# A change to a kernel

A Trainium2 kernel in Tile for eight cores. Each change is traced through the code before it is run; then its result is given, and at the end why.

## The inputs

From the reference program:

~~~python
kernel_name = 'mk_seq_preln_d2_jaxref_r4_ba83b3'
~~~

The reference program's inputs, by name, type and shape, before any split over the cores:

~~~text
L0_attn_x: bfloat16 [8, 512, 256]
L0_attn_Wq: bfloat16 [256, 256]
L0_attn_Aq: bfloat16 [256, 8]
L0_attn_Bq: bfloat16 [8, 256]
L0_attn_Wk: bfloat16 [256, 256]
L0_attn_Ak: bfloat16 [256, 8]
L0_attn_Bk: bfloat16 [8, 256]
L0_attn_Wv: bfloat16 [256, 256]
L0_attn_Av: bfloat16 [256, 8]
L0_attn_Bv: bfloat16 [8, 256]
L0_attn_Wp: bfloat16 [256, 256]
L0_ffn_gate_w: bfloat16 [8, 256]
L0_ffn_gate_bank: bfloat16 [8, 256, 512]
L0_ffn_up_bank: bfloat16 [8, 256, 512]
L0_ffn_down_bank: bfloat16 [8, 512, 256]
L1_attn_W_in: bfloat16 [3072, 256]
L1_attn_b_in: bfloat16 [3072]
L1_attn_W_out: bfloat16 [256, 1024]
L1_attn_b_out: bfloat16 [256]
L1_ffn_w_gate: bfloat16 [704, 256]
L1_ffn_w_up: bfloat16 [704, 256]
L1_ffn_w_down: bfloat16 [256, 704]
~~~

## The kernel

This version passes the check below.

~~~python
import numpy as np
from concourse import mybir
F32 = mybir.dt.float32
BF16 = mybir.dt.bfloat16
AF = mybir.ActivationFunctionType
ALU = mybir.AluOpType
AX = mybir.AxisListType
U16 = mybir.dt.uint16
T = 512
NT = 4
D = 256
GR = 128
Z_LO, Z_HI = 1e-25, 1e25
NE, NO = 8, 3
NSLOT = GR * (NE + NO)
ALL8 = ("core_a", "core_b", "hbm")
def input_shard_spec():
    return {
        "L0_attn_x": (ALL8, None, None),
        "L1_attn_W_in": (ALL8, None),
        "L1_attn_W_out": (None, ALL8),
        "L1_ffn_w_gate": (ALL8, None),
        "L1_ffn_w_up": (ALL8, None),
        "L1_ffn_w_down": (ALL8, None),
    }
def _bf16_split(v, n):
    import ml_dtypes
    parts, rest = [], np.asarray(v, np.float64)
    for _ in range(n):
        p = rest.astype(np.float32).astype(ml_dtypes.bfloat16)
        parts.append(p)
        rest = rest - p.astype(np.float64)
    return parts
def _consts():
    import ml_dtypes
    bf = ml_dtypes.bfloat16
    start = 2.0 ** (-(2.0 ** (-(np.log2(16) - 3))))
    slopes = np.array([start * start**i for i in range(16)])
    kaug = np.zeros((128, 4, T), bf)
    qaug = np.zeros((128, 1), np.float32)
    j = np.arange(T)
    for h in range(16):
        g, p = divmod(h, 4)
        parts = _bf16_split(-slopes[h] * j, 3)
        for r in range(3):
            kaug[32 * p + 16 + r, g, :] = parts[r]
    for p in range(4):
        qaug[32 * p + 16 : 32 * p + 19, 0] = 1.0
    f = np.arange(32, dtype=np.float32) / 31.0
    theta = (10000.0**f).astype(np.float32)
    pos = np.arange(T, dtype=np.float32)[None, :] / theta[:, None]
    cos = np.tile(np.cos(pos), (4, 1)).astype(bf)
    sn = np.sin(pos)
    sin = np.concatenate([sn, -sn, sn, -sn], 0).astype(bf)
    ident = np.eye(128).astype(bf)
    mask = (np.arange(128)[None, :] >= np.arange(128)[:, None]).astype(bf)
    tri = (np.arange(128)[None, :] > np.arange(128)[:, None]).astype(bf)
    identf = np.eye(128).astype(np.float32)
    mneg = np.where(np.arange(128)[None, :] > np.arange(128)[:, None], -1e30, 0.0).astype(bf)
    iota = np.tile(np.arange(GR * NE, dtype=np.uint16)[None, :], (128, 1))
    pidx = (np.arange(128)[:, None] + 128 * np.arange(NE)[None, :]).astype(np.float32)
    low = np.zeros((8, 8), np.float32)
    low[np.arange(8)[:, None] > np.arange(8)[None, :]] = 1.0
    sml = np.zeros((128, 88), np.float32)
    sml[:, 0:8] = np.arange(8, 0, -1)
    sml[:, 8:16] = GR * np.arange(8)
    sml[:, 16:80] = low.reshape(1, 64)
    sml[:, 80:88] = np.arange(8)
    cbf = np.concatenate([ident, mask, tri, mneg], 1)
    cs = np.concatenate([cos, sin], 1)
    cf = np.concatenate([qaug, pidx, sml, np.full((128, 4), -0.5, np.float32)], 1)
    return dict(cbf=cbf, cs=cs, cf=cf, identf=identf, iota=iota, kaug=kaug)
def kernel(tc, ins, outs):
    nc = tc.nc
    C = {k: nc.inline_tensor(v, name="cst_" + k) for k, v in _consts().items()}
    with tc.sbuf_pool(name="flags", bufs=1) as FP:
        rcs = FP.tile([128, 2, NT, 16], F32, name="rcs")
        flags = FP.tile([1, 8, 16], BF16, name="flags")
        bad = FP.tile([1, 1], F32, name="bad")
        badi = FP.tile([1, 1], mybir.dt.int32, name="badi")
        _body(tc, ins, outs[0], C, (rcs, flags, FP))
        nc.vector.tensor_reduce(out=bad[:], in_=flags[:].rearrange("p r f -> p (r f)"), axis=AX.X, op=ALU.max)
        nc.vector.tensor_copy(out=badi[:], in_=bad[:])
        rv = nc.values_load(badi[0:1, 0:1], min_val=0, max_val=1)
        with tc.If(rv > 0):
            _body(tc, ins, outs[0], C, None)
def _body(tc, ins, out, C, guard):
    import contextlib
    from concourse import bass
    nc = tc.nc
    with contextlib.ExitStack() as es:
        P1 = es.enter_context(tc.sbuf_pool(name="p1", bufs=1))
        W2 = es.enter_context(tc.sbuf_pool(name="w2", bufs=2))
        W4 = es.enter_context(tc.sbuf_pool(name="w4", bufs=5))
        PB = es.enter_context(tc.psum_pool(name="pb", bufs=2))
        PS = es.enter_context(tc.psum_pool(name="ps", bufs=1))
        p0cm = tc.sbuf_pool(name="p0", bufs=1)
        P0 = p0cm.__enter__()
        def big(dt=F32, n=1024):
            return PB.tile([128, n], dt, name="pbig", tag="pbig")
        flip = [0]
        def small(shape=(128, 512), dt=F32, tag="C"):
            if tag == "C":
                flip[0] ^= 1
                tag = "C%d" % flip[0]
            return PS.tile(list(shape), dt, name="ps" + tag, tag=tag)
        def cload(name, shape, dt, eng, pool=P1):
            t = pool.tile(shape, dt, name="c_" + name)
            eng.dma_start(out=t[:], in_=C[name][:])
            return t
        def sync_dep(a, b):
            tc.add_manual_dep(a.ins, b.ins.name, mybir.DependencyInfo(mybir.DependencyClass.Sync, mybir.DependencyReason.DATA), reason="order")
        warm = P0.tile([128, 1], F32, name="warm")
        nc.gpsimd.memset(warm[:], 1.0)
        nc.gpsimd.tensor_tensor(out=warm[:], in0=warm[:], in1=warm[:], op=ALU.pow)
        cbf = P1.tile([128, 4, 128], BF16, name="cbf")
        nc.scalar.dma_start(out=cbf[:].rearrange("p a b -> p (a b)"), in_=C["cbf"][:])
        ident, mask, tri, mneg = (cbf[:, i, :] for i in range(4))
        xb = P0.tile([128, NT, D], BF16, name="xb")
        nc.sync.dma_start(out=xb[:], in_=ins["L0_attn_x"][0].rearrange("(t p) d -> p t d", p=128))
        wnat = {n: P0.tile([128, 2, D], BF16, name="wnat" + n) for n in "qkv"}
        anat = P0.tile([128, 3, 2, 8], BF16, name="anat")
        bnat = P0.tile([8, 3, D], BF16, name="bnat")
        def ldw(n, eng):
            eng.dma_start(out=wnat[n][:], in_=ins["L0_attn_W" + n][:, :].rearrange("(c p) d -> p c d", p=128))
        def lda(n, eng):
            eng.dma_start(out=anat[:, "qkv".index(n)], in_=ins["L0_attn_A" + n][:, :].rearrange("(c p) r -> p c r", p=128))
            eng.dma_start(out=bnat[:, "qkv".index(n)], in_=ins["L0_attn_B" + n][:, :])
        ldw("q", nc.scalar)
        lda("q", nc.sync)
        lda("k", nc.sync)
        ldw("k", nc.sync)
        lda("v", nc.scalar)
        ldw("v", nc.scalar)
        cf = P1.tile([128, 101], F32, name="cf")
        nc.sync.dma_start(out=cf[:], in_=C["cf"][:])
        qaug, pidx, sml, mhalf = cf[:, 0:1], cf[:, 1:9], cf[:, 9:97], cf[:, 97:101]
        kaug = cload("kaug", [128, 4, T], BF16, nc.sync, P0)
        wp = P0.tile([128, 2, D], BF16, name="wp")
        nc.sync.dma_start(out=wp[:], in_=ins["L0_attn_Wp"][:, :].rearrange("(c p) d -> p c d", p=128))
        gw = P0.tile([8, D], BF16, name="gw")
        nc.sync.dma_start(out=gw[:], in_=ins["L0_ffn_gate_w"][:, :])
        win_s = P0.tile([128, 3, D], BF16, name="win_s")
        nc.sync.dma_start(out=win_s[:], in_=ins["L1_attn_W_in"][:, :].rearrange("(c p) d -> p c d", p=128))
        wo_s = P0.tile([128, 2, 128], BF16, name="wo_s")
        nc.sync.dma_start(out=wo_s[:], in_=ins["L1_attn_W_out"][:, :].rearrange("(c p) d -> p c d", p=128))
        NF = 512 + 704
        fw = P0.tile([88, NF], BF16, name="fw")
        bqk = P1.tile([24, 128], BF16, name="bqk")
        bo = P1.tile([1, D], BF16, name="bo")
        cs = P1.tile([128, 2 * T], BF16, name="cs")
        bT = P1.tile([128, 16], F32, name="bT")
        bvT = P1.tile([128, 8], BF16, name="bvT")
        crow = P1.tile([1, D], BF16, name="crow")
        cosT, sinT = cs[:, 0:T], cs[:, T : 2 * T]
        ones = P1.tile([128, 128], BF16, name="ones")
        nc.vector.memset(ones[:], 1.0)
        gball = P1.tile([128, 8, 2, 512], BF16, name="gball", tag="m0")
        uball = P1.tile([128, 8, 2, 512], BF16, name="uball", tag="m1")
        dball = P1.tile([128, 8, 4, D], BF16, name="dball", tag="m2")
        x = P1.tile([128, NT, D], F32, name="x")
        def ln_tile(t, tag):
            st = W2.tile([128, 6], F32, name="st", tag="st" + tag)
            mv = W2.tile([128, 2], F32, name="mv", tag="mv" + tag)
            nc.vector.bn_stats(out=st[:], in_=x[:, t, :])
            nc.vector.bn_aggr(out=mv[:], in_=st[:])
            rs = W2.tile([128, 1], F32, name="rs", tag="rs" + tag)
            nc.vector.tensor_scalar_add(rs[:], mv[:, 1:2], 1e-5)
            rstd = W2.tile([128, 1], F32, name="rstd", tag="rstd" + tag)
            nc.gpsimd.tensor_tensor(out=rstd[:], in0=rs[:], in1=mhalf[:, 0:1], op=ALU.pow)
            return mv, rstd
        def normalize(dst, t, tag, src=None):
            mv, rstd = ln_tile(t, tag)
            return nc.vector.tensor_scalar(out=dst, in0=x[:, t, :] if src is None else src, scalar1=mv[:, 0:1], scalar2=rstd[:, 0:1], op0=ALU.subtract, op1=ALU.mult)
        def transposed(dst, src, eng, tag="C"):
            pt = small((128, 2, 128), BF16, tag)
            for c in range(2):
                nc.tensor.transpose(pt[:, c, :], src[:, c * 128 : c * 128 + 128], ident)
            if eng is nc.scalar:
                return nc.scalar.copy(out=dst, in_=pt[:])
            return eng.tensor_copy(out=dst, in_=pt[:])
        wqk = {n: P0.tile([128, 2, 16, 32], BF16, name="wT" + n) for n in "qk"}
        for n in "qk":
            nc.gpsimd.memset(wqk[n][:], 0.0)
        wvT = P0.tile([128, 2, D], BF16, name="wTv")
        xn = P0.tile([128, NT, D], BF16, name="xn", tag="xn")
        xT0 = P0.tile([128, 2, T], BF16, name="xT", tag="xT")
        st = P0.tile([128, NT, 6], F32, name="st0")
        mv = P0.tile([128, NT, 2], F32, name="mv0")
        rs = P0.tile([128, NT], F32, name="rs0")
        rstd = P0.tile([128, NT], F32, name="rstd0")
        for t in range(NT):
            nc.vector.bn_stats(out=st[:, t, :], in_=xb[:, t, :])
        for t in range(NT):
            nc.vector.bn_aggr(out=mv[:, t, :], in_=st[:, t, :])
        nc.vector.tensor_scalar_add(rs[:], mv[:, :, 1], 1e-5)
        nc.gpsimd.tensor_tensor(out=rstd[:], in0=rs[:], in1=mhalf, op=ALU.pow)
        va = P0.tile([128, NT, 16, 17], BF16, name="va")
        nc.gpsimd.memset(va[:], 1.0)
        aT = P0.tile([8, 3, D], BF16, name="aT")
        pa = small((8, 3, D), BF16)
        for n in range(3):
            for c in range(2):
                nc.tensor.transpose(pa[:, n, c * 128 : (c + 1) * 128], anat[:, n, c, :], ident)
        nc.vector.tensor_scalar_mul(aT[:], pa[:], 2.0)
        for ni, n in enumerate("qkv"):
            pw = small((128, 2, D), tag="AB"[ni] if ni < 2 else "C")
            for kc in range(2):
                for oc in range(2):
                    nc.tensor.matmul(pw[:, kc, oc * 128 : oc * 128 + 128], lhsT=wnat[n][:, oc, kc * 128 : kc * 128 + 128], rhs=ident, start=kc + oc == 0, stop=False)
            for kc in range(2):
                nc.tensor.matmul(pw[:, kc, :], lhsT=bnat[:, ni, kc * 128 : kc * 128 + 128], rhs=aT[:, ni, :], start=False, stop=kc == 1)
            if n == "v":
                nc.scalar.copy(out=wvT[:], in_=pw[:])
            else:
                for kc in range(2):
                    (nc.scalar.copy if kc else nc.vector.tensor_copy)(out=wqk[n][:, kc, :, 0:16], in_=pw[:, kc, :].rearrange("p (h e) -> p h e", e=16))
        for t in range(NT):
            nc.vector.tensor_scalar(out=xn[:, t, :], in0=xb[:, t, :], scalar1=mv[:, t, 0:1], scalar2=rstd[:, t : t + 1], op0=ALU.subtract, op1=ALU.mult)
            last = transposed(xT0[:, :, t * 128 : t * 128 + 128], xn[:, t, :], nc.scalar if t % 2 else nc.vector)
        def rcp(layer, t, h, n):
            if guard is None:
                return W2.tile([128, n], F32, name="rc%d" % n)[:]
            return guard[0][:, layer, t, h : h + n]
        NPAIR = (4, 2, 1, 1)
        def attn_tile(t, score, score_nat, pv, scale, mask_eng):
            w = (t + 1) * 128
            if guard is None:
                for pr in range(8):
                    for i in range(2):
                        ps = big()
                        score_nat(ps[:, 0:w], i, pr)
                        nc.tensor.matmul(ps[:, t * 128 : w], lhsT=ident, rhs=mneg, start=False, stop=True)
                        nm = W2.tile([128, 1], F32, name="nm")
                        nc.vector.tensor_reduce(out=nm[:], in_=ps[:, 0:w], axis=AX.X, op=ALU.max)
                        nc.vector.tensor_scalar_mul(nm[:], nm[:], -scale)
                        pn = W4.tile([128, 2, 512], BF16, name="pn", tag="pt")
                        nc.scalar.activation(out=pn[:, 0, 0:w], in_=ps[:, 0:w], func=AF.Exp, scale=scale, bias=nm[:, 0:1])
                        pT = small((128, 4, 128), BF16)
                        for kb in range(t + 1):
                            nc.tensor.transpose(pT[:, kb, :], pn[:, 0, kb * 128 : kb * 128 + 128], ident)
                        nc.vector.tensor_copy(out=pn[:, 1, 0:w], in_=pT[:, 0 : t + 1, :].rearrange("p k q -> p (k q)"))
                        pv(pr, i, [(kb, pn[:, 1, kb * 128 : kb * 128 + 128]) for kb in range(t + 1)])
                return
            for u in range(8 // NPAIR[t]):
                prs = range(u * NPAIR[t], (u + 1) * NPAIR[t])
                ps = big()
                for pi, pr in enumerate(prs):
                    for kb in range(t + 1):
                        for i in range(2):
                            o = i * 512 + pi * w + kb * 128
                            pm = mask_eng is None and kb == t
                            if pm:
                                nc.tensor.matmul(ps[:, o : o + 128], lhsT=mneg, rhs=ident, start=True, stop=False)
                            score(ps[:, o : o + 128], i, pr, kb, not pm)
                pt = W4.tile([128, 2, 512], BF16, name="pt", tag="pt")
                tot = NPAIR[t] * w
                nc.scalar.activation(out=pt[:, :, 0:tot], in_=ps[:].rearrange("p (i n) -> p i n", i=2)[:, :, 0:tot], func=AF.Exp, scale=scale)
                if mask_eng is not None:
                    dg = pt[:, :, 0:tot].rearrange("p i (a n) -> p i a n", n=w)[:, :, :, t * 128 : w]
                    mb = mask.unsqueeze(1).unsqueeze(1).broadcast_to([128, 2, NPAIR[t], 128])
                    mask_eng.tensor_tensor(out=dg, in0=dg, in1=mb, op=ALU.mult)
                for pi, pr in enumerate(prs):
                    for i in range(2):
                        pv(pr, i, [(kb, pt[:, i, pi * w + kb * 128 : pi * w + kb * 128 + 128]) for kb in range(t + 1)])
        qT = P0.tile([128, 4, T], BF16, name="qT")
        kT = P0.tile([128, 4, T], BF16, name="kT")
        for g in range(4):
            pq = small()
            for kc in range(2):
                nc.tensor.matmul(pq[:], lhsT=wqk["q"][:, kc, 4 * g : 4 * g + 4, :].rearrange("p h e -> p (h e)"), rhs=xT0[:, kc, :], start=kc == 0, stop=kc == 1)
            nc.scalar.activation(out=qT[:, g, :], in_=pq[:], func=AF.Identity, bias=qaug[:, 0:1], scale=0.25)
            pk = small()
            for kc in range(2):
                nc.tensor.matmul(pk[:], lhsT=wqk["k"][:, kc, 4 * g : 4 * g + 4, :].rearrange("p h e -> p (h e)"), rhs=xT0[:, kc, :], start=kc == 0, stop=kc == 1)
            nc.vector.tensor_tensor(out=kT[:, g, :], in0=pk[:], in1=kaug[:, g, :], op=ALU.add)
        for t in range(NT):
            pv_ = small((128, D))
            for kc in range(2):
                nc.tensor.matmul(pv_[:], lhsT=xT0[:, kc, t * 128 : t * 128 + 128], rhs=wvT[:, kc, :], start=kc == 0, stop=kc == 1)
            nc.vector.tensor_copy(out=va[:, t, :, 0:16], in_=pv_[:].rearrange("p (h e) -> p h e", e=16))
        wpT = P0.tile([128, 2, D], BF16, name="wpT")
        pp = small((128, 2, D), BF16)
        for g in range(2):
            for c in range(2):
                nc.tensor.transpose(pp[:, g, c * 128 : c * 128 + 128], wp[:, c, g * 128 : g * 128 + 128], ident)
        nc.scalar.copy(out=wpT[:], in_=pp[:])
        gwT = P1.tile([128, 2, 8], BF16, name="gwT")
        pg = small((128, 2, 8), BF16)
        for c in range(2):
            nc.tensor.transpose(pg[:, c, :], gw[:, c * 128 : c * 128 + 128], ident[0:8, 0:8])
        nc.vector.tensor_copy(out=gwT[:], in_=pg[:])
        nc.gpsimd.tensor_copy(out=x[:], in_=xb[:])
        nc.gpsimd.memset(fw[:, 512:1216], 1.0)
        def after(i_):
            sync_dep(i_, last)
        identf = P0.tile([128, 128], F32, name="identf")
        iota = P0.tile([128, GR * NE], U16, name="iota")
        after(nc.sync.dma_start(out=identf[:], in_=C["identf"][:]))
        after(nc.sync.dma_start(out=iota[:], in_=C["iota"][:]))
        for e in range(0, 8, 2):
            for d_, nm in ((gball, "gate"), (uball, "up"), (dball, "down")):
                after(nc.sync.dma_start(out=d_[:, e : e + 2], in_=ins["L0_ffn_%s_bank" % nm][e : e + 2].rearrange("e (c p) h -> p e c h", p=128)))
        after(nc.sync.dma_start(out=fw[:, 0:256], in_=ins["L1_ffn_w_gate"][:, :]))
        after(nc.sync.dma_start(out=fw[:, 256:512], in_=ins["L1_ffn_w_up"][:, :]))
        after(nc.sync.dma_start(out=fw[0:32, 512:1216], in_=ins["L1_ffn_w_down"][:, :]))
        after(nc.sync.dma_start(out=cs[:], in_=C["cs"][:]))
        after(nc.sync.dma_start(out=bqk[:], in_=ins["L1_attn_b_in"][:].rearrange("(c p) -> c p", p=128)))
        after(nc.sync.dma_start(out=bo[:], in_=ins["L1_attn_b_out"][:].unsqueeze(0)))
        pay_a = [P0.tile([128, 384], BF16, name="pay_a%d" % kc) for kc in range(2)]
        pay_o = P0.tile([128, D], BF16, name="pay_o")
        pay_g = P0.tile([128, 2, 2, 88], BF16, name="pay_g")
        pay_d = P0.tile([88, 8, 32], BF16, name="pay_d")
        ev_a = [P1.tile([128, 8, 384], BF16, name="ev_a%d" % kc) for kc in range(2)]
        ev_o = P1.tile([128, 8, D], BF16, name="ev_o")
        ev_g = P1.tile([128, 8, 2, 2, 88], BF16, name="ev_g")
        ev_d = P1.tile([88, 8, 8, 32], BF16, name="ev_d")
        def quant(dst, src, parts, ncol, pool, tag, meng, segs, gate):
            nb = ncol // 16
            blk = lambda a: a.rearrange("p (b e) -> p b e", e=16)
            sc = pool.tile([parts, nb], F32, name="qsc", tag=tag + "sc")
            sync_dep(nc.vector.tensor_reduce(out=sc[:], in_=blk(src), axis=AX.X, op=ALU.max, apply_absolute_value=True), gate)
            nc.vector.tensor_scalar(out=sc[:], in0=sc[:], scalar1=1.0 / 6.0, scalar2=1e-12, op0=ALU.mult, op1=ALU.max)
            ri = pool.tile([parts, nb], F32, name="qri", tag=tag + "ri")
            nc.vector.reciprocal(ri[:], sc[:])
            nc.vector.tensor_scalar(out=ri[:], in0=ri[:], scalar1=1.0 - 2.0**-22, scalar2=None, op0=ALU.mult)
            xs = pool.tile([parts, ncol], F32, name="qx", tag=tag + "x")
            meng.tensor_tensor(out=blk(xs[:]), in0=blk(src), in1=ri[:].unsqueeze(2).broadcast_to([parts, nb, 16]), op=ALU.mult)
            cc = pool.tile([parts, ncol], F32, name="qc", tag=tag + "c")
            nc.scalar.activation(out=cc[:], in_=xs[:], func=AF.Abs, scale=float(2**22))
            xr = pool.tile([parts, ncol], F32, name="qr", tag=tag + "r")
            nc.vector.scalar_tensor_tensor(out=xr[:], in0=cc[:], scalar=float(2**22), in1=xs[:], op0=ALU.max, op1=ALU.add)
            nc.vector.scalar_tensor_tensor(out=xs[:], in0=cc[:], scalar=float(2**22), in1=xr[:], op0=ALU.max, op1=ALU.subtract, reverse1=True)
            b0 = 0
            for n_ in segs:
                sb_ = slice(b0, b0 + n_)
                meng.tensor_tensor(out=dst[:, b0 * 16 : b0 * 16 + n_ * 16].rearrange("p (e b) -> p b e", b=n_), in0=blk(xs[:])[:, sb_], in1=sc[:, sb_].unsqueeze(2).broadcast_to([parts, n_, 16]), op=ALU.mult)
                b0 += n_
        def fquant(dst, src, nb, tag, meng):
            n = nb * 16
            eb = lambda a: a.rearrange("p (e b) -> p e b", b=nb)
            bc = lambda a: a.unsqueeze(1).broadcast_to([128, 16, nb])
            am = F3.tile([128, nb], F32, name="am", tag=tag + "am")
            nc.vector.tensor_reduce(out=am[:], in_=src.rearrange("p (e b) -> p b e", b=nb), axis=AX.X, op=ALU.max, apply_absolute_value=True)
            sc = F3.tile([128, nb], BF16, name="sc", tag=tag + "sc")
            nc.vector.tensor_scalar(out=sc[:], in0=am[:], scalar1=1.0 / 6.0, scalar2=1e-12, op0=ALU.mult, op1=ALU.max)
            ri = F3.tile([128, nb], BF16, name="ri", tag=tag + "ri")
            with nc.allow_low_precision("block scales in bf16"):
                nc.vector.reciprocal(ri[:], sc[:])
            xs = F3.tile([128, n], BF16, name="xs", tag=tag + "xs")
            nc.vector.tensor_tensor(out=eb(xs[:]), in0=eb(src), in1=bc(ri[:]), op=ALU.mult)
            cu = F3.tile([128, n], U16, name="cu", tag=tag + "cu")
            nc.vector.tensor_scalar(out=cu[:], in0=xs[:].bitcast(U16), scalar1=0x7F80, scalar2=0x0040, op0=ALU.bitwise_and, op1=ALU.bitwise_or)
            nc.vector.tensor_scalar(out=cu[:], in0=cu[:], scalar1=float(0x3FC0), scalar2=float(0x300), op0=ALU.max, op1=ALU.add)
            cb_ = cu[:].bitcast(BF16)
            nc.vector.tensor_tensor(out=xs[:], in0=xs[:], in1=cb_, op=ALU.add)
            nc.vector.tensor_tensor(out=xs[:], in0=xs[:], in1=cb_, op=ALU.subtract)
            meng.tensor_tensor(out=eb(dst), in0=eb(xs[:]), in1=bc(sc[:]), op=ALU.mult)
        def prep_attn_weights():
            for kc in range(2):
                pw = small((128, 384), BF16, "B")
                for c in range(3):
                    nc.tensor.transpose(pw[:, c * 128 : c * 128 + 128], win_s[:, c, kc * 128 : kc * 128 + 128], ident)
                nc.vector.tensor_copy(out=pay_a[kc][:], in_=pw[:])
            pw = small((128, D), BF16, "B")
            for c in range(2):
                nc.tensor.transpose(pw[:, c * 128 : c * 128 + 128], wo_s[:, c, :], ident)
            nc.vector.tensor_copy(out=pay_o[:], in_=pw[:])
            with tc.collective(replica_groups=[list(range(8))], shared_outs=[ev_a[0][:], ev_a[1][:], ev_o[:]], sems=1) as cc:
                (recv,) = cc.sems
                for dst, src in ((ev_a[0][:], pay_a[0][:]), (ev_a[1][:], pay_a[1][:]), (ev_o[:], pay_o[:])):
                    cc.remote_dma_broadcast_einops(dst, src, remote_sem=recv, repeat="R p f -> S p R f")
                cc.wait_inc(recv, 48, acquire=[ev_a[0][:], ev_a[1][:], ev_o[:]])
        def prep_ffn_weights(routed):
            fq = P0.tile([88, NF], BF16, name="fq")
            quant(fq[:], fw[:], 88, NF, P0, "wq", nc.gpsimd, (16, 16, 44), routed)
            pw = small((128, 4, 88), BF16, "B")
            for m in range(2):
                for kc in range(2):
                    nc.tensor.transpose(pw[:, 2 * m + kc, :], fq[:, m * 256 + kc * 128 : m * 256 + kc * 128 + 128], ident[0:88, 0:88])
            nc.vector.tensor_copy(out=pay_g[:].rearrange("p m c f -> p (m c) f"), in_=pw[:])
            pw = small((88, 8, 32), BF16, "B")
            for c in range(8):
                nc.tensor.transpose(pw[:, c, :], fq[0:32, 512 + c * 88 : 512 + c * 88 + 88], ident[0:32, 0:32])
            nc.vector.tensor_copy(out=pay_d[:], in_=pw[:])
            with tc.collective(replica_groups=[list(range(8))], shared_outs=[ev_g[:], ev_d[:]], sems=1) as cc:
                (recv,) = cc.sems
                fl = lambda t, s: t[:].rearrange(s)
                cc.remote_dma_broadcast_einops(fl(ev_g, "p r m c f -> p r (m c f)"), fl(pay_g, "p m c f -> p (m c f)"), remote_sem=recv, repeat="R p f -> S p R f")
                cc.remote_dma_broadcast_einops(fl(ev_d, "p r m c -> p r (m c)"), fl(pay_d, "p m c -> p (m c)"), remote_sem=recv, repeat="R p f -> S p R f")
                cc.wait_inc(recv, 32, acquire=[ev_g[:], ev_d[:]])
        xT1 = P0.tile([128, 2, T], BF16, name="xT1", tag="xT1")
        xn1 = P0.tile([128, NT, D], BF16, name="xn1", tag="xn1")
        pl = P0.tile([128, NT, 8], F32, name="lg")
        ots = []
        for t in range(NT):
            po = small((128, 16, 17), tag="A")
            def score(ap, i, pr, kb, first, t=t):
                g, p = pr % 4, 32 * (2 * (pr // 4) + i)
                nc.tensor.matmul(ap, lhsT=kT[p : p + 32, g, kb * 128 : kb * 128 + 128], rhs=qT[p : p + 32, g, t * 128 : t * 128 + 128], start=True, stop=True)
            def score_nat(ap, i, pr, t=t):
                g, p = pr % 4, 32 * (2 * (pr // 4) + i)
                nc.tensor.matmul(ap, lhsT=qT[p : p + 32, g, t * 128 : t * 128 + 128], rhs=kT[p : p + 32, g, 0 : (t + 1) * 128], start=True, stop=False)
            def pv(pr, i, blocks, po=po):
                h = 4 * (pr % 4) + 2 * (pr // 4) + i
                for kb, b in blocks:
                    nc.tensor.matmul(po[:, h, :], lhsT=b, rhs=va[:, kb, h, :], start=kb == 0, stop=kb == len(blocks) - 1)
            attn_tile(t, score, score_nat, pv, 1.0, nc.vector)
            rc = rcp(0, t, 0, 16)
            nc.vector.reciprocal(rc, po[:, :, 16])
            ot = W4.tile([128, D], BF16, name="ot", tag="ot0")
            ots.append(ot)
            nc.vector.tensor_tensor(out=ot[:].rearrange("p (h e) -> p h e", e=16), in0=po[:, :, 0:16], in1=rc.unsqueeze(2).broadcast_to([128, 16, 16]), op=ALU.mult)
        for t in range(NT):
            ot = ots[t]
            oT = W2.tile([128, 2, 128], BF16, name="oT")
            transposed(oT[:], ot[:], nc.vector)
            py = small((128, D))
            for c in range(2):
                nc.tensor.matmul(py[:], lhsT=oT[:, c, :], rhs=wpT[:, c, :], start=c == 0, stop=c == 1)
            nc.vector.tensor_tensor(out=x[:, t, :], in0=x[:, t, :], in1=py[:], op=ALU.add)
            normalize(xn1[:, t, :], t, "b")
            transposed(xT1[:, :, t * 128 : t * 128 + 128], xn1[:, t, :], nc.vector)
            pg = small((128, 8))
            for kc in range(2):
                nc.tensor.matmul(pg[:], lhsT=xT1[:, kc, t * 128 : t * 128 + 128], rhs=gwT[:, kc, :], start=kc == 0, stop=kc == 1)
            nc.vector.tensor_copy(out=pl[:, t, :], in_=pg[:])
        prep_attn_weights()
        b48 = lambda a: a.unsqueeze(2).broadcast_to([128, NT, 8])
        mx = P1.tile([128, NT], F32, name="mx")
        wt = P1.tile([128, NT, 8], F32, name="wt")
        oh = P1.tile([128, NT, 8], BF16, name="oh")
        nc.vector.tensor_reduce(out=mx[:], in_=pl[:], axis=AX.X, op=ALU.max)
        nc.vector.tensor_tensor(out=wt[:], in0=pl[:], in1=b48(mx[:]), op=ALU.is_ge)
        nc.vector.tensor_tensor(out=wt[:], in0=wt[:], in1=sml[:, 0:8].unsqueeze(1).broadcast_to([128, NT, 8]), op=ALU.mult)
        nc.vector.tensor_reduce(out=mx[:], in_=wt[:], axis=AX.X, op=ALU.max)
        nc.vector.tensor_tensor(out=oh[:], in0=wt[:], in1=b48(mx[:]), op=ALU.is_equal)
        pr_ = small((128, NT, 8))
        for t in range(NT):
            for j in range(t + 1):
                nc.tensor.matmul(pr_[:, t, :], lhsT=(tri if j == t else ones[:]), rhs=oh[:, j, :], start=j == 0, stop=j == t)
        pc = small((128, 8))
        for j in range(NT):
            nc.tensor.matmul(pc[:], lhsT=ones[:], rhs=oh[:, j, :], start=j == 0, stop=j == NT - 1)
        bt8 = lambda a: a.unsqueeze(1).broadcast_to([128, NT, 8])
        gm = P0.tile([128, NT, NSLOT], BF16, name="gm")
        xg = P0.tile([128, 2, NSLOT], BF16, name="xg")
        gt = P0.tile([128, NE + NO, T], BF16, name="gt")
        y = P0.tile([128, NE + NO, D], BF16, name="y")
        def select(sv):
            nc.vector.tensor_tensor(out=sv[:], in0=sv[:], in1=oh[:], op=ALU.mult)
            slot = P0.tile([128, NT], F32, name="slot%d" % len(slots))
            nc.vector.tensor_reduce(out=slot[:], in_=sv[:], axis=AX.X, op=ALU.add)
            slots.append(slot)
            return slot
        def gather(slot, i0, s0, n):
            for t in range(NT):
                last_ = nc.vector.tensor_scalar(out=gm[:, t, s0 : s0 + n], in0=iota[:, i0 : i0 + n], scalar1=slot[:, t : t + 1], scalar2=None, op0=ALU.is_equal)
            for kc in range(2):
                pgt = small((128, n))
                for t in range(NT):
                    nc.tensor.matmul(pgt[:], lhsT=xn1[:, t, kc * 128 : kc * 128 + 128], rhs=gm[:, t, s0 : s0 + n], start=t == 0, stop=t == NT - 1)
                nc.scalar.copy(out=xg[:, kc, s0 : s0 + n], in_=pgt[:])
            return last_
        def slot_rows(slot, i):
            psl = small()
            for t in range(NT):
                nc.tensor.matmul(psl[:, t * 128 : t * 128 + 128], lhsT=slot[:, t : t + 1].broadcast_to([128, 128]), rhs=identf[:], start=True, stop=True)
            srow = P0.tile([128, T], U16, name="srow%d" % i)
            nc.scalar.copy(out=srow[:], in_=psl[:])
            return srow
        slots = []
        sv = P0.tile([128, NT, 8], F32, name="sv")
        over = P0.tile([128, NT, 8], F32, name="over")
        nc.vector.tensor_scalar(out=over[:], in0=pr_[:], scalar1=float(GR), scalar2=4096.0, op0=ALU.is_ge, op1=ALU.mult)
        nc.vector.tensor_tensor(out=sv[:], in0=pr_[:], in1=bt8(sml[:, 8:16]), op=ALU.add)
        nc.vector.tensor_tensor(out=sv[:], in0=sv[:], in1=over[:], op=ALU.add)
        slot1 = select(sv)
        gather(slot1, 0, 0, 512)
        ntl = P0.tile([128, 8], F32, name="ntl")
        nc.vector.tensor_scalar(out=ntl[:], in0=pc[:], scalar1=1.0 / GR, scalar2=(GR - 1.0) / GR - 0.5 + 0.5 / GR, op0=ALU.mult, op1=ALU.add)
        rank = P0.tile([128, NT, 8], F32, name="rank")
        nc.vector.tensor_copy(out=rank[:], in_=pr_[:])
        routed = gather(slot1, 512, 512, 512)
        nc.vector.tensor_scalar(out=ntl[:], in0=ntl[:], scalar1=float(2**23), scalar2=-float(2**23), op0=ALU.add, op1=ALU.add)
        nc.vector.tensor_scalar(out=ntl[:], in0=ntl[:], scalar1=-1.0, scalar2=0.0, op0=ALU.add, op1=ALU.max)
        pre = P0.tile([128, 8, 8], F32, name="pre")
        nc.vector.tensor_tensor(out=pre[:], in0=ntl[:].unsqueeze(1).broadcast_to([128, 8, 8]), in1=sml[:, 16:80].rearrange("p (a b) -> p a b", a=8), op=ALU.mult)
        st8 = P0.tile([128, 8], F32, name="st8")
        nc.vector.tensor_reduce(out=st8[:], in_=pre[:], axis=AX.X, op=ALU.add)
        inc = P0.tile([1, 8], F32, name="inc")
        nc.vector.tensor_tensor(out=inc[:], in0=st8[0:1, :], in1=ntl[0:1, :], op=ALU.add)
        cmp_ = P0.tile([1, NO, 8], F32, name="cmp")
        nc.vector.tensor_tensor(out=cmp_[:], in0=inc[:].unsqueeze(1).broadcast_to([1, NO, 8]), in1=sml[0:1, 80 : 80 + NO].unsqueeze(2).broadcast_to([1, NO, 8]), op=ALU.is_le)
        eid = P0.tile([1, NO], F32, name="eid")
        nc.vector.tensor_reduce(out=eid[:], in_=cmp_[:], axis=AX.X, op=ALU.add)
        eidi = P0.tile([1, NO], mybir.dt.int32, name="eidi")
        nc.vector.tensor_scalar(out=eidi[:], in0=eid[:], scalar1=7.0, scalar2=1024.0, op0=ALU.min, op1=ALU.mult)
        nc.vector.tensor_scalar(out=st8[:], in0=st8[:], scalar1=float(GR), scalar2=float(-GR), op0=ALU.mult, op1=ALU.add)
        nc.vector.tensor_scalar(out=over[:], in0=over[:], scalar1=-1.0, scalar2=4096.0, op0=ALU.mult, op1=ALU.add)
        nc.vector.tensor_tensor(out=rank[:], in0=rank[:], in1=over[:], op=ALU.add)
        nc.vector.tensor_tensor(out=rank[:], in0=rank[:], in1=bt8(st8[:]), op=ALU.add)
        slot2 = select(rank)
        gather(slot2, 0, GR * NE, GR * NO)
        srow1 = slot_rows(slot1, 1)
        srow2 = slot_rows(slot2, 2)
        gbf = gball[:].rearrange("p e c h -> p (e c h)")
        ubf = uball[:].rearrange("p e c h -> p (e c h)")
        dbf = dball[:].rearrange("p e c h -> p (e c h)")
        pX = [small((128, 2, D)) for _ in range(2)]
        if flip[0]:
            pX.reverse()
        def scatter(j):
            for t in range(NT):
                nc.tensor.matmul(pX[t // 2][:, t % 2, :], lhsT=gt[:, j, t * 128 : t * 128 + 128], rhs=y[:, j, :], start=j == 0 and t % 2 == 0, stop=j == NE + NO - 1 and t % 2 == 1)
        for j in range(NE + NO):
            pa = big()
            if j < NE:
                for hc in range(4):
                    for m, wb in ((0, gball), (1, uball)):
                        o = m * 512 + hc * 128
                        for kc in range(2):
                            nc.tensor.matmul(pa[:, o : o + 128], lhsT=wb[:, j, kc, hc * 128 : hc * 128 + 128], rhs=xg[:, kc, j * GR : j * GR + GR], start=kc == 0, stop=kc == 1)
            else:
                off = nc.tensor.value_load(eidi[0:1, j - NE : j - NE + 1], min_val=0, max_val=7 * 1024)
                for m, wb in ((0, gbf), (1, ubf)):
                    for kc in range(2):
                        nc.tensor.matmul(pa[:, m * 512 : m * 512 + 512], lhsT=xg[:, kc, j * GR : j * GR + GR], rhs=wb[:, bass.ds(off + kc * 512, 512)], start=kc == 0, stop=kc == 1)
            sl = W2.tile([128, 512], BF16, name="sl")
            nc.scalar.activation(out=sl[:], in_=pa[:, 0:512], func=AF.Silu)
            hT = W2.tile([128, 4, 128], BF16, name="hT")
            hg = hT if j < NE else W2.tile([128, 4, 128], BF16, name="hg")
            nc.vector.tensor_tensor(out=hg[:].rearrange("p c s -> p (c s)"), in0=sl[:], in1=pa[:, 512:1024], op=ALU.mult)
            if j >= NE:
                ph = small((128, 4, 128), BF16, "B")
                for c in range(4):
                    nc.tensor.transpose(ph[:, c, :], hg[:, c, :], ident)
                nc.vector.tensor_copy(out=hT[:], in_=ph[:])
            nc.vector.tensor_scalar(out=gt[:, j, :], in0=(srow1 if j < NE else srow2)[:], scalar1=pidx[:, j % NE : j % NE + 1], scalar2=None, op0=ALU.is_equal)
            py = small((128, D), tag="AB"[j % 2] if j < NE else "A")
            for c in range(4):
                nc.tensor.matmul(py[:], lhsT=hT[:, c, :], rhs=dball[:, j, c, :] if j < NE else dbf[:, bass.ds(off + c * 256, 256)], start=c == 0, stop=c == 3)
            nc.scalar.copy(out=y[:, j, :], in_=py[:])
            if j >= 1:
                scatter(j - 1)
            if j == 7:
                prep_ffn_weights(routed)
        scatter(NE + NO - 1)
        for t in range(NT):
            nc.vector.tensor_tensor(out=x[:, t, :], in0=x[:, t, :], in1=pX[t // 2][:, t % 2, :], op=ALU.add)
        pb_ = small((128, 24), BF16, "B")
        nc.tensor.transpose(pb_[:], bqk[:], ident[0:24, 0:24])
        nc.vector.tensor_copy(out=bT[:], in_=pb_[:, 0:16])
        nc.vector.tensor_copy(out=bvT[:], in_=pb_[:, 16:24])
        pcr = small((1, D), tag="B")
        for c in range(8):
            nc.tensor.matmul(pcr[:], lhsT=bvT[:, c : c + 1], rhs=ev_o[:, c, :], start=c == 0, stop=c == 7)
        nc.vector.tensor_tensor(out=crow[:], in0=pcr[:], in1=bo[:], op=ALU.add)
        p0cm.__exit__(None, None, None)
        L1 = es.enter_context(tc.sbuf_pool(name="l1", bufs=1, reuse_waits="tile"))
        L4 = es.enter_context(tc.sbuf_pool(name="l4", bufs=4, reuse_waits="tile"))
        L2 = es.enter_context(tc.sbuf_pool(name="l2", bufs=2, reuse_waits="tile"))
        F3 = es.enter_context(tc.sbuf_pool(name="f3", bufs=3, reuse_waits="tile"))
        evf = [ev_a[kc][:].rearrange("p r f -> p (r f)") for kc in range(2)]
        qk = P1.tile([128, 16, T], BF16, name="qk", tag="m0")
        sw = P1.tile([128, 16, T], BF16, name="sw", tag="m1")
        rk = P1.tile([128, 8, T], BF16, name="rk", tag="m2")
        rq = L1.tile([128, 2, 8, T], BF16, name="rq")
        vt = L1.tile([128, NT, 16, 65], BF16, name="vt")
        nc.scalar.copy(out=vt[:, :, :, 64:65].rearrange("p t h o -> p (t h o)"), in_=ones[:, 0:64])
        ob = L1.tile([128, NT, D], BF16, name="ob")
        xT2 = L1.tile([128, 2, T], BF16, name="xT2")
        st = L1.tile([128, NT, 6], F32, name="st2")
        mv = L1.tile([128, NT, 2], F32, name="mv2")
        rs = L1.tile([128, NT], F32, name="rs2")
        rstd = L1.tile([128, NT], F32, name="rstd2")
        xn2 = L1.tile([128, NT, D], BF16, name="xn2")
        for t in range(NT):
            nc.vector.bn_stats(out=st[:, t, :], in_=x[:, t, :])
        for t in range(NT):
            nc.vector.bn_aggr(out=mv[:, t, :], in_=st[:, t, :])
        nc.vector.tensor_scalar_add(rs[:], mv[:, :, 1], 1e-5)
        nc.gpsimd.tensor_tensor(out=rstd[:], in0=rs[:], in1=mhalf, op=ALU.pow)
        for t in range(NT):
            nc.vector.tensor_scalar(out=xn2[:, t, :], in0=x[:, t, :], scalar1=mv[:, t, 0:1], scalar2=rstd[:, t : t + 1], op0=ALU.subtract, op1=ALU.mult)
            transposed(xT2[:, :, t * 128 : t * 128 + 128], xn2[:, t, :], nc.scalar)
        for i in range(2):
            nc.gpsimd.memset(rq[64 * (1 - i) : 64 * (1 - i) + 64, i], 0.0)
        tags = ["B", "C0", "C1"]
        n_ = 0
        adds = []
        def rope_add():
            g, t1 = adds.pop(0)
            for i in range(2):
                hp = slice(64 * i, 64 * i + 64)
                nc.vector.tensor_tensor(out=rq[hp, i, 2 * g : 2 * g + 2], in0=t1[hp, 0:2], in1=sw[hp, 4 * g : 4 * g + 2], op=ALU.add)
            nc.gpsimd.tensor_tensor(out=rk[:, 2 * g : 2 * g + 2], in0=t1[:, 2:4], in1=sw[:, 4 * g + 2 : 4 * g + 4], op=ALU.add)
        for g in range(4):
            for s_, cc_ in enumerate((2 * g, 2 * g + 1, 8 + 2 * g, 9 + 2 * g)):
                pq = PS.tile([128, T], F32, name="pq", tag=tags[n_ % 3])
                n_ += 1
                for kc in range(2):
                    nc.tensor.matmul(pq[:], lhsT=evf[kc][:, cc_ * 128 : cc_ * 128 + 128], rhs=xT2[:, kc, :], start=kc == 0, stop=kc == 1)
                nc.scalar.activation(out=qk[:, 4 * g + s_, :], in_=pq[:], func=AF.Identity, bias=bT[:, cc_ : cc_ + 1])
            gs = slice(4 * g, 4 * g + 4)
            t1 = L2.tile([128, 4, T], BF16, name="t1")
            t2 = L2.tile([128, 4, T], BF16, name="t2")
            cb = cosT.unsqueeze(1).broadcast_to([128, 4, T])
            sb = sinT.unsqueeze(1).broadcast_to([128, 4, T])
            nc.vector.tensor_tensor(out=t2[:], in0=qk[:, gs], in1=cb, op=ALU.mult)
            nc.vector.tensor_tensor(out=t1[:], in0=qk[:, gs], in1=sb, op=ALU.mult)
            for blk in range(4):
                src = (blk ^ 1) * 32
                nc.sync.dma_start(out=sw[blk * 32 : blk * 32 + 32, gs], in_=t2[src : src + 32])
            adds.append((g, t1))
            if g:
                rope_add()
        rope_add()
        for t in range(NT):
            for hf in range(2):
                pv_ = PS.tile([128, T], F32, name="pv_", tag=tags[n_ % 3])
                n_ += 1
                for kc in range(2):
                    nc.tensor.matmul(pv_[:], lhsT=xT2[:, kc, t * 128 : t * 128 + 128], rhs=evf[kc][:, 2048 + hf * 512 : 2048 + hf * 512 + 512], start=kc == 0, stop=kc == 1)
                nc.scalar.copy(out=vt[:, t, hf * 8 : hf * 8 + 8, 0:64], in_=pv_[:].rearrange("p (h e) -> p h e", e=64))
        def attend(t):
            ot = L4.tile([128, 1024], BF16, name="ot1")
            cur = {}
            def score(ap, i, pr, kb, first):
                nc.tensor.matmul(ap, lhsT=rk[:, pr, kb * 128 : kb * 128 + 128], rhs=rq[:, i, pr, t * 128 : t * 128 + 128], start=first, stop=True)
            def score_nat(ap, i, pr):
                nc.tensor.matmul(ap, lhsT=rq[:, i, pr, t * 128 : t * 128 + 128], rhs=rk[:, pr, 0 : (t + 1) * 128], start=True, stop=False)
            def pv(pr, i, blocks):
                h = 2 * pr + i
                if h % 4 == 0:
                    cur["po"] = small((128, 4, 65), tag="A")
                po = cur["po"]
                for kb, b in blocks:
                    nc.tensor.matmul(po[:, h % 4, :], lhsT=b, rhs=vt[:, kb, h, :], start=kb == 0, stop=kb == len(blocks) - 1)
                if h % 4 == 3:
                    rc = rcp(1, t, h - 3, 4)
                    nc.vector.reciprocal(rc, po[:, :, 64])
                    nc.vector.tensor_tensor(out=ot[:, (h - 3) * 64 : (h + 1) * 64].rearrange("p (h e) -> p h e", e=64), in0=po[:, :, 0:64], in1=rc.unsqueeze(2).broadcast_to([128, 4, 64]), op=ALU.mult)
            attn_tile(t, score, score_nat, pv, 0.125, None)
            return ot
        def ffn(t, ot):
            X = ("C0", "C1", "C0", "A")[t]
            late = t >= 2
            def evac(dst, src):
                if late:
                    nc.scalar.copy(out=dst, in_=src)
                else:
                    nc.vector.tensor_copy(out=dst, in_=src)
            pt = small((128, 8, 128), BF16, X)
            for c in range(8):
                nc.tensor.transpose(pt[:, c, :], ot[:, c * 128 : c * 128 + 128], ident)
            oT = F3.tile([128, 8, 128], BF16, name="oT1")
            evac(oT[:], pt[:])
            py = small((128, D), tag=X)
            for c in range(8):
                nc.tensor.matmul(py[:], lhsT=oT[:, c, :], rhs=ev_o[:, c, :], start=c == 0, stop=False)
            nc.tensor.matmul(py[:], lhsT=ones[0:1, :], rhs=crow[:], start=False, stop=True)
            nc.vector.tensor_tensor(out=x[:, t, :], in0=x[:, t, :], in1=py[:], op=ALU.add)
            xn3 = F3.tile([128, D], BF16, name="xnf")
            normalize(xn3[:].rearrange("p (e b) -> p b e", b=16), t, "d", x[:, t, :].rearrange("p (b e) -> p b e", e=16))
            xq = F3.tile([128, D], BF16, name="xq")
            fquant(xq[:], xn3[:], 16, "fx", nc.vector)
            xqT = F3.tile([128, 2, 128], BF16, name="xqT")
            transposed(xqT[:], xq[:], nc.scalar if late else nc.vector, X)
            h = F3.tile([128, 704], BF16, name="h")
            if late:
                up = F3.tile([128, 704], BF16, name="up")
            for hf in range(4):
                tag = X if hf % 2 == 0 else "B"
                pa = big() if t == 3 and hf % 2 else small((128, 512), tag=tag)
                for m in range(2):
                    for kc in range(2):
                        nc.tensor.matmul(pa[:, m * 176 : m * 176 + 176], lhsT=xqT[:, kc, :], rhs=ev_g[:, hf * 2 : hf * 2 + 2, m, kc, :], start=kc == 0, stop=kc == 1)
                be = lambda a: a.rearrange("p (b e) -> p b e", e=16)
                hv = h[:].rearrange("p (e b) -> p b e", b=44)[:, hf * 11 : hf * 11 + 11, :]
                if late:
                    nc.scalar.activation(out=hv, in_=be(pa[:, 0:176]), func=AF.Silu)
                    nc.scalar.copy(out=up[:].rearrange("p (e b) -> p b e", b=44)[:, hf * 11 : hf * 11 + 11, :], in_=be(pa[:, 176:352]))
                else:
                    sg = F3.tile([128, 176], F32, name="sg")
                    nc.scalar.activation(out=sg[:], in_=pa[:, 0:176], func=AF.Tanh, scale=0.5)
                    nc.vector.scalar_tensor_tensor(out=sg[:], in0=sg[:], scalar=1.0, in1=pa[:, 0:176], op0=ALU.add, op1=ALU.mult)
                    nc.vector.scalar_tensor_tensor(out=hv, in0=be(sg[:]), scalar=0.5, in1=be(pa[:, 176:352]), op0=ALU.mult, op1=ALU.mult)
            if late:
                nc.vector.tensor_tensor(out=h[:], in0=h[:], in1=up[:], op=ALU.mult)
            hq = F3.tile([128, 704], BF16, name="hq")
            fquant(hq[:], h[:], 44, "fh", nc.vector)
            pt = small((88, 8, 128), BF16, X)
            for c in range(8):
                nc.tensor.transpose(pt[:, c, :], hq[:, c * 88 : c * 88 + 88], ident)
            hqT = F3.tile([88, 8, 128], BF16, name="hqT")
            evac(hqT[:], pt[:])
            py = small((128, D), tag=X)
            for c in range(8):
                nc.tensor.matmul(py[:], lhsT=hqT[:, c, :], rhs=ev_d[:, :, c, :], start=c == 0, stop=c == 7)
            nc.vector.tensor_tensor(out=ob[:, t, :], in0=x[:, t, :], in1=py[:], op=ALU.add)
        ots = [attend(0), attend(1)]
        ffn(0, ots[0])
        ots.append(attend(2))
        ffn(1, ots[1])
        ots.append(attend(3))
        if guard is not None:
            rcs, flags, FP = guard
            rf = rcs[:].rearrange("p l t h -> p (l t h)")
            lo = FP.tile([128, 128], F32, name="lo")
            nc.vector.tensor_scalar(out=lo[:], in0=rf, scalar1=Z_LO, scalar2=None, op0=ALU.is_ge)
            nc.vector.scalar_tensor_tensor(out=lo[:], in0=rf, scalar=Z_HI, in1=lo[:], op0=ALU.is_le, op1=ALU.mult)
            okr = FP.tile([128, 1], F32, name="okr")
            nc.vector.tensor_reduce(out=okr[:], in_=lo[:], axis=AX.X, op=ALU.min)
            okb = FP.tile([128, 1], BF16, name="okb")
            nc.vector.tensor_copy(out=okb[:], in_=okr[:])
            pk_ = big()[0:1, 0:16]
            nc.tensor.matmul(pk_, lhsT=okb[:], rhs=ones[:, 0:16], start=True, stop=True)
            mybad = FP.tile([1, 16], BF16, name="mybad")
            nc.vector.tensor_scalar(out=mybad[:], in0=pk_, scalar1=127.5, scalar2=None, op0=ALU.is_lt)
        ffn(2, ots[2])
        ffn(3, ots[3])
        every = P1.tile([128, NT, 8, D], BF16, name="every", tag="m1")
        shared = [every[:]]
        if guard is not None:
            shared.append(guard[1][:])
        with tc.collective(replica_groups=[list(range(8))], shared_outs=shared, sems=NT + 1) as cc:
            for t in range(NT):
                cc.remote_dma_broadcast_einops(every[:, t], ob[:, t, :], remote_sem=cc.sems[t], repeat="R p f -> S p R f")
                cc.wait_inc(cc.sems[t], 16, acquire=[every[:, t]])
                trig = cc.last_trigger
                if t == 0 and guard is not None:
                    n_ = cc.remote_dma_broadcast_einops(flags[:], mybad[:], remote_sem=cc.sems[NT], repeat="R p f -> S p R f")
                    cc.wait_inc(cc.sems[NT], n_, acquire=[flags[:]])
        for t in range(NT):
            st_ = (nc.sync if t % 2 else nc.scalar).dma_start(out=out[:, t * 128 : t * 128 + 128, :].rearrange("r p d -> p r d"), in_=every[:, t])
            if t == 2:
                sync_dep(st_, trig)
~~~

## The check

Each version is built for the chip and then run in the instruction-level simulator with its race detector on. The run must end, and the outputs must be finite and agree with the reference within bounds. A version can fail by a data race, a semaphore race, a deadlock, NaN or inf, wrong values, a read of memory that it has not written, or a refusal by the build. The simulator fills memory that was never written with NaN and refuses most reads of bytes that still belong to an earlier tile. Tile gives a tile its slot at its first write; tiles of one tag take their slots in the order in which the code first writes them, while other ready work may be reordered; a deadlock over slots is found when the kernel is built.

## Change 1, to the kernel above

~~~diff
--- before.py
+++ after.py
@@ -236,7 +236,7 @@
                         nc.vector.tensor_scalar_mul(nm[:], nm[:], -scale)
                         pn = W4.tile([128, 2, 512], BF16, name="pn", tag="pt")
                         nc.scalar.activation(out=pn[:, 0, 0:w], in_=ps[:, 0:w], func=AF.Exp, scale=scale, bias=nm[:, 0:1])
-                        pT = small((128, 4, 128), BF16)
+                        pT = small((128, 4, 128), BF16, "B")
                         for kb in range(t + 1):
                             nc.tensor.transpose(pT[:, kb, :], pn[:, 0, kb * 128 : kb * 128 + 128], ident)
                         nc.vector.tensor_copy(out=pn[:, 1, 0:w], in_=pT[:, 0 : t + 1, :].rearrange("p k q -> p (k q)"))
@@ -633,7 +633,7 @@
             def pv(pr, i, blocks):
                 h = 2 * pr + i
                 if h % 4 == 0:
-                    cur["po"] = small((128, 4, 65), tag="A")
+                    cur["po"] = small((128, 4, 65), tag=("A", "C1")[h // 4 % 2])
                 po = cur["po"]
                 for kb, b in blocks:
                     nc.tensor.matmul(po[:, h % 4, :], lhsT=b, rhs=vt[:, kb, h, :], start=kb == 0, stop=kb == len(blocks) - 1)
@@ -644,7 +644,7 @@
             attn_tile(t, score, score_nat, pv, 0.125, None)
             return ot
         def ffn(t, ot):
-            X = ("C0", "C1", "C0", "A")[t]
+            X = ("C0", "B", "C0", "A")[t]
             late = t >= 2
             def evac(dst, src):
                 if late:
@@ -671,8 +671,8 @@
             if late:
                 up = F3.tile([128, 704], BF16, name="up")
             for hf in range(4):
-                tag = X if hf % 2 == 0 else "B"
-                pa = big() if t == 3 and hf % 2 else small((128, 512), tag=tag)
+                odd = hf % 2 and late
+                pa = big() if odd and t == 3 else small((128, 512), tag="B" if odd else X)
                 for m in range(2):
                     for kc in range(2):
                         nc.tensor.matmul(pa[:, m * 176 : m * 176 + 176], lhsT=xqT[:, kc, :], rhs=ev_g[:, hf * 2 : hf * 2 + 2, m, kc, :], start=kc == 0, stop=kc == 1)
~~~

### Trace

1. Hunks in order.
   - Hunk 1, `attn_tile` with `guard is None`: `pT` (128×4×128 BF16, 1024 B per partition) takes tag "B" instead of flipping C0/C1.
   - Hunk 2, `attend`/`pv`: `po` (128×4×65 F32, 1040 B) alternates tags A and C1.
   - Hunk 3, `ffn`: X for t=1 becomes "B" instead of "C1".
   - Hunk 4, `ffn`: `pa` takes X for every hf when t<2. For t=2 it takes B on odd hf, for t=3 `big()` on odd hf.

2. Banks. `PS` has bufs=1 and tags A, B, C0, C1, each at most 2048 B, so four banks. `PB` has two slots of 1024 F32 (4 KiB), so four more. No tag is new and no tile exceeds 2 KiB, so the total stays at eight banks.

3. Does dropping sixteen flips per `attn_tile` shift later C0/C1 picks? The removed calls number 8 pairs × 2 = 16 per tile, which is even, so `flip[0]` ends each tile as before. Even a shifted parity would be caught for `pX` by `if flip[0]: pX.reverse()`.

4. Hunk 1, first layer of the fallback. `po` holds A over the tile. Each trip writes `ps`, then `pn[:, 0]`, then transposes into `pT` on B, then copies to `pn[:, 1]`, then `pv` accumulates into A. B is freed by that vector copy, which depends on nothing in a later trip. The next B user, `prep_attn_weights`, follows in code order. No cycle arises there.

5. Hunk 1 with hunk 2, second layer of the fallback. At pr=2, i=0, h=4, `po` is requested on C1 and stays open until h=7. Meanwhile `pT` is needed at h=5, 6, 7. Had it still flipped to C1, it would wait for a `po` that itself waits for it. With "B" passed, `small` skips the flip branch and the wait cannot form.

6. Hunk 2, indices. `h // 4 % 2` gives h=0→A, 4→C1, 8→A, 12→C1. For t=0, NPAIR is 4, so prs 0..3 give h 0..7; for t=3 each unit gives two heads. In every case h rises in order, so `cur["po"]` is set at h%4==0 and read through `rcp`/`reciprocal`/`tensor_tensor` at h%4==3 before being replaced. The A tile for h=8 waits for the readers of h=0..3, which need no later tile.

7. Does sharing a bank among four heads lose sums? Each head runs kb from 0 to t with start at kb==0, finishing before the next head starts. The Trainium skill's PSUM page says a first matmul's flag clears written-bits over the bank, not data, so finished heads keep their values. In C1 the geometry is identical.

8. Who else holds C1 while attention runs? The `pv_` projection tiles precede `attend(0)` in code and are drained by `nc.scalar.copy`. After that `ffn` uses C0, B, C0, A; its `transposed` gets X explicitly. So C1 belongs to `po` alone.

9. Hunk 3, `ffn(1)` on B. Sequence: `pt` (2048 B) → `evac` → `py` → add into x → `transposed` → four `pa` → `pt` (88×8×128) → `py`. Each is read out before the following one's first write; the first `py` is last read by the x add, ahead of `normalize`. One slot suffices.

10. Hunk 4, values. For t=0, `odd` is 0 or False, giving C0 four times; t=1 gives B four times. At t=2, hf 0..3 gives C0, B, C0, B; at t=3 A, big, A, big, as previously. In the early path `pa` is read by Tanh and two vector operations before the next hf overwrites it: serialised, never circular. The m=1 group starts after m=0 has stopped, so its bit clearing does no harm.

11. B across tiles. Normal path order: projections, `ffn(1)`, then odd trips of `ffn(2)`. Fallback order: `pT` of attend(0), (1), (2), then `ffn(1)`, then `pT` of attend(3), then `ffn(2)`. `ffn(1)` needs only `ots[1]`, `crow`, `ev_*` and F3 slots, none held by attend(3). Even if attend(3) fills all five W4 "pt" slots while waiting for B, `ffn(1)` takes none of them. A behaves similarly: `ffn(3)` comes after attend(3)'s last `po`.

12. Engines and ordering. Operands, engines and shapes are unchanged; transposes keep BF16 outputs, with even contiguous runs. Two engines meeting in a re-used bank are ordered by Tile's release dependencies. Semaphores, collectives and arithmetic are untouched.

13. Weighing: no fault survives. The riskiest new access is `po` on C1 with `pT` needed in its lifetime, closed by `pT = small((128, 4, 128), BF16, "B")`; next is B shared by attend(3) and `ffn(1)`, closed by code order. The forecast is a pass.

Verdict before the run: it passes the check (chance of passing: 93 in 100).

### Result

The version passed the check.

## Why change 1 passed

A near version deadlocked:

~~~text
concourse.bass_interp.DeadlockException: Deadlock detected!
Tile psC1_4852 (needed by I-4853, InstMatmult from kernel.py::241) is waiting for a slot of tag 'C1' of pool 'ps' (bufs=1); all of that tag's slots are held by psC1_4830.
Tile pn_4914 (needed by I-4915, InstActivation from kernel.py::238) is waiting for a slot of tag 'pt' of pool 'w4' (bufs=5); all of that tag's slots are held by pn_4850, pn_4862, pn_4877, pn_4890, pn_4902.
Tile pbig_4936 (needed by I-4937, InstMatmult from kernel.py::632) is waiting for a slot of tag 'pbig' (without tag= or offset=, a tile's tag is its name) of pool 'pb' (bufs=2); all of that tag's slots are held by pbig_4908, pbig_4923.
[cut]
~~~

From that version to this one:

~~~diff
--- before.py
+++ after.py
@@ -237,5 +237,5 @@
                         pn = W4.tile([128, 2, 512], BF16, name="pn", tag="pt")
                         nc.scalar.activation(out=pn[:, 0, 0:w], in_=ps[:, 0:w], func=AF.Exp, scale=scale, bias=nm[:, 0:1])
-                        pT = small((128, 4, 128), BF16)
+                        pT = small((128, 4, 128), BF16, "B")
                         for kb in range(t + 1):
                             nc.tensor.transpose(pT[:, kb, :], pn[:, 0, kb * 128 : kb * 128 + 128], ident)
~~~

The easiest place to break is the fallback arm, where `attn_tile` runs with `guard is None`. In `attend`, `po` for heads 4 to 7 and 12 to 15 now sits in "C1", a tag with one slot. It is released only after the `reciprocal` and `tensor_tensor` at `h % 4 == 3`. Each of those heads first needs its own `pT`.

`pT = small((128, 4, 128), BF16, "B")` keeps that buffer off C1. With `small((128, 4, 128), BF16)` the tag alternates between C0 and C1, so at least one of three consecutive heads asks for C1 while `po` holds it.

The near run shows this. `psC1_4852`, needed by `I-4853` at line 241, the transpose into `pT`, waits for `psC1_4830`. That holder is `po`: of the tiles on C1 in `attend`, only `po` stays open past its own trip. `pn_4850` is stuck with that `pT`, and later trips fill the five "pt" slots and then "pbig".

The rule, from the code and the message: a tile on a bufs=1 tag must not stay open across work that requests the same tag and that its own last reader depends on. In the passing version B's other holders, such as `ffn(1)`, drain without needing a later `pT`.

On a chip. No chip run of this version is shown, and a pass in the simulator leaves that open.

The trace in hindsight. The forecast was right. Step 5 decided it: `po` open on C1 from h=4 to h=7 while `pT` is needed at h=5, 6 and 7, which is the wait shown by the near run. Step 11's list of what `ffn(1)` needs leaves out `x` and the W2 slots that `ln_tile` takes, which attend(3) does not hold either. Recounts agree: 16 `pT` calls per tile, 1024 B and 1040 B tiles, eight banks, head 4 at pr=2 and i=0. The pass settles step 11's doubt about B shared between attend(3) and `ffn(1)`: the build found no cycle over slots there. No step rested on left-out lines.

To carry over. When a long-lived accumulator is moved to a single-slot PSUM tag, list every tile first written between its first write and its last reader that this reader depends on, including those in a fallback branch and those whose tag a helper picks by alternation, and check that none can land on that tag.
